# Node-type lookup packed two types to a 16-bit word, with half-width tables and a shift-and-mask unpacking on the vector engine

A Trainium2 kernel in raw Bass, reviewed for correctness before it was run.

## The reference

~~~python
import numpy as np
import jax
import jax.numpy as jnp
def _softmax(x, axis=-1):
    return jax.nn.softmax(x, axis=axis)
def _gelu(x):
    return jax.nn.gelu(x, approximate=True)
def _silu(x):
    return jax.nn.silu(x)
def _sigmoid(x):
    return jax.nn.sigmoid(x)
def _layernorm(x, axis=-1, eps=1e-05):
    m = jnp.mean(x, axis=axis, keepdims=True)
    v = jnp.var(x, axis=axis, keepdims=True)
    return (x - m) / jnp.sqrt(v + eps)
def _scatter_add(tgt, idx, src, axis=0):
    return tgt.at[idx].add(src)
def _segment_sum(src, seg, n):
    return jax.ops.segment_sum(src, seg, n)
kernel_name = 'mk_gnn_preln_d2_gnn_r64_6a6c5a'
def setup_inputs(seed: int=0):
    np.random.seed(seed)
    _w = jnp.asarray
    def _rec_inputs():
        import jax
        import jax.numpy as jnp
        _gk = jax.random.key(seed)
        x = -0.0007083 + 1.001 * jax.random.normal(jax.random.fold_in(_gk, 1), (100000, 48), jnp.float32)
        src = jax.random.randint(jax.random.fold_in(_gk, 2), (25000,), 0, 100000, jnp.int32)
        dst = jnp.minimum((100000 * jax.random.uniform(jax.random.fold_in(_gk, 3), (25000,)) ** 2.0).astype(jnp.int32), 99999)
        _o = jnp.argsort(dst, stable=True)
        src = src[_o]
        dst = dst[_o]
        edge_attr_40 = jax.random.uniform(jax.random.fold_in(_gk, 13), (25000, 40), jnp.float32, 0.0, 1)
        edge_type_8 = jax.random.randint(jax.random.fold_in(_gk, 15), (25000,), 0, 8, jnp.int32)
        edge_weight = jax.random.uniform(jax.random.fold_in(_gk, 16), (25000,), jnp.float32, 0.0, 6.99999)
        edge_weight1 = jax.random.uniform(jax.random.fold_in(_gk, 17), (25000, 1), jnp.float32, 0.0, 1)
        node_type_119 = jax.random.randint(jax.random.fold_in(_gk, 18), (100000,), 0, 119, jnp.int32)
        node_vec = jax.random.uniform(jax.random.fold_in(_gk, 19), (100000,), jnp.float32, 0.0, 1.49999)
        return (x, src, dst, edge_attr_40, edge_type_8, edge_weight, edge_weight1, node_type_119, node_vec)
    x, src, dst, edge_attr_40, edge_type_8, edge_weight, edge_weight1, node_type_119, node_vec = _rec_inputs()
    def _L0_gnn_setup():
        import jax, jax.numpy as jnp
        import numpy as np
        CUTOFF = 6.0
        LN_EPS = 1e-05
        key = jax.random.key(seed)
        ks = jax.random.split(key, 16)
        N, E, H, R, NEL, G = (50000, 12500, 48, 40, 119, 32)
        inp = {'h': jax.random.normal(ks[0], (N, H), jnp.float32), 'edge_index': jax.random.randint(ks[1], (2, E), 0, N, jnp.int64), 'edge_attr': jax.random.uniform(ks[2], (E, R), jnp.float32), 'distances': jax.random.uniform(ks[3], (E,), jnp.float32) * 7.0, 'atom_z': jax.random.randint(ks[4], (N,), 0, NEL, jnp.int64), 'node_mult': jax.random.uniform(ks[5], (N,), jnp.float32) + 0.5, 'batch': jnp.zeros((N,), jnp.int64), 'W1': jax.random.normal(ks[6], (H, R), jnp.float32) / np.sqrt(R), 'b1': jax.random.normal(ks[7], (H,), jnp.float32) * 0.01, 'W2': jax.random.normal(ks[8], (H, H), jnp.float32) / np.sqrt(H), 'b2': jax.random.normal(ks[9], (H,), jnp.float32) * 0.01, 'emb': jax.random.normal(ks[10], (NEL, G), jnp.float32) * 0.01, 'adaptW': jax.random.normal(ks[11], (G, G), jnp.float32) * 0.01, 'gamma': jnp.ones((H,), jnp.float32), 'beta': jnp.zeros((H,), jnp.float32)}
        return inp
    _L0_gnn_all = _L0_gnn_setup()
    _L0_gnn_in = {k: v for k, v in _L0_gnn_all.items() if k in ('W1', 'b1', 'W2', 'b2', 'emb', 'adaptW', 'gamma', 'beta')}
    del _L0_gnn_all
    def _L1_gnn_setup():
        import jax, jax.numpy as jnp
        import numpy as np
        N_NODES = 50000
        N_EDGES = 25000
        IN_FEAT = 48
        OUT_FEAT = 48
        NUM_RELS = 8
        key = jax.random.key(seed)
        ks = jax.random.split(key, 9)
        s1 = float(np.sqrt(2.0) * np.sqrt(6.0 / (IN_FEAT + IN_FEAT)))
        s2 = float(np.sqrt(2.0) * np.sqrt(6.0 / (IN_FEAT + OUT_FEAT)))
        return {'inputs': jax.random.normal(ks[0], (N_NODES, IN_FEAT), dtype=jnp.float32), 'norm': jax.random.uniform(ks[1], (N_EDGES, 1), dtype=jnp.float32), 'weight1': jax.random.uniform(ks[2], (NUM_RELS, IN_FEAT, IN_FEAT), jnp.float32, -s1, s1), 'weight2': jax.random.uniform(ks[3], (NUM_RELS, IN_FEAT, OUT_FEAT), jnp.float32, -s2, s2), 'bias1': jax.random.normal(ks[4], (IN_FEAT,), dtype=jnp.float32) * 0.1, 'bias2': jax.random.normal(ks[5], (OUT_FEAT,), dtype=jnp.float32) * 0.1, 'src': jax.random.randint(ks[6], (N_EDGES,), 0, N_NODES, dtype=jnp.int64) if jax.config.jax_enable_x64 else jax.random.randint(ks[6], (N_EDGES,), 0, N_NODES).astype(jnp.int32), 'dst': jax.random.randint(ks[7], (N_EDGES,), 0, N_NODES).astype(jnp.int32), 'rel_type': jax.random.randint(ks[8], (N_EDGES,), 0, NUM_RELS).astype(jnp.int32)}
    _L1_gnn_all = _L1_gnn_setup()
    _L1_gnn_in = {k: v for k, v in _L1_gnn_all.items() if k in ('weight1', 'weight2', 'bias1', 'bias2')}
    del _L1_gnn_all
    return {'x': x, 'src': src, 'dst': dst, 'edge_attr_40': edge_attr_40, 'edge_type_8': edge_type_8, 'edge_weight': edge_weight, 'edge_weight1': edge_weight1, 'node_type_119': node_type_119, 'node_vec': node_vec, 'L0_gnn_W1': _L0_gnn_in['W1'], 'L0_gnn_b1': _L0_gnn_in['b1'], 'L0_gnn_W2': _L0_gnn_in['W2'], 'L0_gnn_b2': _L0_gnn_in['b2'], 'L0_gnn_emb': _L0_gnn_in['emb'], 'L0_gnn_adaptW': _L0_gnn_in['adaptW'], 'L0_gnn_gamma': _L0_gnn_in['gamma'], 'L0_gnn_beta': _L0_gnn_in['beta'], 'L1_gnn_weight1': _L1_gnn_in['weight1'], 'L1_gnn_weight2': _L1_gnn_in['weight2'], 'L1_gnn_bias1': _L1_gnn_in['bias1'], 'L1_gnn_bias2': _L1_gnn_in['bias2']}
def reference(x, src, dst, edge_attr_40, edge_type_8, edge_weight, edge_weight1, node_type_119, node_vec, L0_gnn_W1, L0_gnn_b1, L0_gnn_W2, L0_gnn_b2, L0_gnn_emb, L0_gnn_adaptW, L0_gnn_gamma, L0_gnn_beta, L1_gnn_weight1, L1_gnn_weight2, L1_gnn_bias1, L1_gnn_bias2):
    import jax
    import jax.numpy as jnp
    def _L0_gnn_ref(h, edge_index, edge_attr, distances, atom_z, node_mult, batch, W1, b1, W2, b2, emb, adaptW, gamma, beta):
        import jax, jax.numpy as jnp
        import numpy as np
        CUTOFF = 6.0
        LN_EPS = 1e-05
        src, dst = (edge_index[0], edge_index[1])
        N = h.shape[0]
        gate = jax.nn.silu(edge_attr @ W1.T + b1) @ W2.T + b2
        ei = emb[atom_z[src]]
        ej = emb[atom_z[dst]]
        adapt_logit = jnp.sum(ei * (ej @ adaptW.T), axis=-1, keepdims=True)
        gate = gate + adapt_logit
        cw = jnp.where(distances < CUTOFF, 0.5 * (jnp.cos(jnp.pi * distances / CUTOFF) + 1.0), 0.0)
        mj = node_mult[dst]
        msg = gate * h[dst] * (cw * mj)[:, None]
        agg = jax.ops.segment_sum(msg, src, num_segments=N)
        tot = jax.ops.segment_sum(mj, src, num_segments=N)
        agg = agg / jnp.clip(tot, 1e-08, None)[:, None]
        x = h + agg
        mu = jnp.mean(x, axis=-1, keepdims=True)
        var = jnp.mean(jnp.square(x - mu), axis=-1, keepdims=True)
        return (x - mu) / jnp.sqrt(var + LN_EPS) * gamma + beta
    def _L1_gnn_ref(inputs, norm, weight1, weight2, bias1, bias2, src, dst, rel_type):
        import jax, jax.numpy as jnp
        import numpy as np
        N_NODES = 50000
        N_EDGES = 25000
        IN_FEAT = 48
        OUT_FEAT = 48
        NUM_RELS = 8
        h1 = jax.nn.relu(jnp.einsum('ni,rij->nrj', inputs, weight1) + bias1)
        h2 = jnp.einsum('nrj,rjo->nro', h1, weight2)
        msg = h2[src, rel_type] * norm
        agg = jax.ops.segment_sum(msg, dst, num_segments=inputs.shape[0])
        return jax.nn.relu(agg + bias2)
    edge_index = jnp.stack([src, dst])
    batch0 = jnp.zeros((100000,), jnp.int32)
    h = jnp.maximum(_layernorm(x, axis=-1), 0.0)
    x = x + _L0_gnn_ref(h, edge_index, edge_attr_40, edge_weight, node_type_119, node_vec, batch0, L0_gnn_W1, L0_gnn_b1, L0_gnn_W2, L0_gnn_b2, L0_gnn_emb, L0_gnn_adaptW, L0_gnn_gamma, L0_gnn_beta)
    h = jnp.maximum(_layernorm(x, axis=-1), 0.0)
    x = x + _L1_gnn_ref(h, edge_weight1, L1_gnn_weight1, L1_gnn_weight2, L1_gnn_bias1, L1_gnn_bias2, src, dst, edge_type_8)
    return x
_drawn_inputs = setup_inputs
def setup_inputs(seed=0):
    import zlib
    import numpy as np
    out = dict(_drawn_inputs(seed))
    spreads = {'L0_gnn_gamma': (1.0, 0.2), 'L0_gnn_beta': (0.0, 0.1)}
    factors = {'node_vec': 64.0,
     'L0_gnn_b1': 56.771,
     'L0_gnn_b2': 38.141,
     'L0_gnn_emb': 64.0,
     'L0_gnn_adaptW': 64.0,
     'L1_gnn_bias1': 5.931}
    for name, (base, spread) in spreads.items():
        noise = np.random.default_rng([zlib.crc32(name.encode()), seed]).standard_normal(out[name].shape)
        drawn = base * np.exp(spread * noise) if base else spread * noise
        out[name] = jnp.asarray(drawn.astype(out[name].dtype))
    for name, factor in factors.items():
        out[name] = (out[name] * factor).astype(out[name].dtype)
    return out
~~~

## The kernel before

This version passed the check below.

Parts that the change does not touch are left out, as marked.

~~~python
from contextlib import ExitStack
import concourse.bass as bass
from concourse import mybir
import numpy as np
F32 = mybir.dt.float32
I32 = mybir.dt.int32
BF16 = mybir.dt.bfloat16
ALU = mybir.AluOpType
ACT = mybir.ActivationFunctionType
AX_X = mybir.AxisListType.X
P = 128
N = 100000
E = 25000
H = 48
RAD = 40
NREL = 8
NTYPE = 119
GEMB = 32
CUTOFF = 6.0
EPS = 1e-5
TILES = 4
BE = TILES * P
NBLOCK = -(-E // BE)
COLS = NBLOCK * TILES
NR = 16
NP = NBLOCK * P * NR
NT = NP + TILES * P
NULL = N
assert NULL < NP
TW = H + 2
AW = H + 1
XW = 2 * AW
G = TILES + NR
LO = 2 * P
NHI = NP // LO
assert NHI * LO == NP
CW1 = NREL * H
KC = CW1 // P
OFF = -1.0e30
HALF = 64
PC = NR * H
HR = NR // 2
KEPT = PC + 2 * G
AHEAD = 34
ARRIVE = 8
LAG = 18
LAG1 = 4
AHEAD1 = 6
FIRST = 4
BEHIND = 2
STEPS = 14
PRERUN = FIRST + 2 * STEPS
T2S = 3
SKEW = 4
ROUNDS = NBLOCK + SKEW
assert SKEW % 2 == 0 and SKEW > T2S
FILLS = 14
RUN = 788
assert NT * XW % (FILLS * RUN) == 0
SLOTS = 4
RES = 38
POOL_SET = 15
CONSTS = 13
def place(t):
    return sum(P * (u + 1) for u in range(t))
WIN = place(TILES)
def build(nc, table, both, xt_in_dram, xn_in_dram, types, edge_src, edge_dst, src_rows, dst_rows, edge_feat, dist, norm, rel,
          w1t, b1, w2b, embt, adaptt, gamma, beta, rw1, rb1, rw2, rb2, out):
    agg0 = nc.dram_tensor("agg0", [2 * NT, AW], F32).ap()
    agg1 = nc.dram_tensor("agg1", [NT, H], F32).ap()
    kept = nc.dram_tensor("kept", [NBLOCK, P, KEPT], F32).ap()
    x_mid = nc.dram_tensor("x_mid", [NBLOCK, P, PC], F32).ap()
    low = nc.dram_tensor("low", [NBLOCK, BE], BF16).ap()
# ... lines 74 to 79 left out
    with ExitStack() as ctx:
        def sb(name, shape, dt=F32):
            return ctx.enter_context(nc.sbuf_tensor(name, shape, dt))
        def sem(name):
            return ctx.enter_context(nc.semaphore(name))
# ... lines 85 to 135 left out
        sums1 = ring_of(sb, LAG1, "sums1", [P, TILES, H])
        junk_l = t2[0][:, :, :].rearrange("p r w -> p (r w)")
        junk_q = t2[1][:, :, :].rearrange("p r w -> p (r w)")
        words = t2[2][:, :, :].rearrange("p r w -> p (r w)").bitcast(I32)
        types_in = words[:, 0:2 * NHI]
        src_in = words[0:NBLOCK, 2 * NHI:2 * NHI + BE]
        low_int = words[0:NBLOCK, 2 * NHI + BE:2 * NHI + 2 * BE]
        low_sb = kept_in[0][0:NBLOCK, 0:BE // 2].bitcast(BF16)
        with ExitStack() as stage_one:
            def sb1(name, shape, dt=F32):
                return stage_one.enter_context(nc.sbuf_tensor(name, shape, dt))
            centre = sb1("centre", [2 * H, 2 * H])
            iota_type = sb1("iota_type", [P, NTYPE])
            iota_hi = sb1("iota_hi", [P, NHI])
            iota_lo = sb1("iota_lo", [P, 2])
            bias_rows = sb1("bias_rows", [P, NR, H])
            half_pi = sb1("half_pi", [P, 1])
            w1t_sb = sb1("w1t_sb", [RAD, H])
            b1_sb = sb1("b1_sb", [P, 1])
            w2b_sb = sb1("w2b_sb", [P, H])
            embt_sb = sb1("embt_sb", [GEMB, NTYPE])
            adaptt_sb = sb1("adaptt_sb", [GEMB, GEMB])
            ada = sb1("ada", [GEMB, NTYPE])
            q_sb = sb1("q_sb", [NTYPE, NTYPE])
            dist_sb = sb1("dist_sb", [P, COLS])
            cw_a = sb1("cw_a", [P, COLS])
            cw_b = sb1("cw_b", [P, COLS])
            cw_all = sb1("cw_all", [P, COLS])
            key_all = sb1("key_all", [P, COLS], I32)
            turn0_all = sb1("turn0_all", [P, COLS])
            hi_int = sb1("hi_int", [P, COLS], I32)
            hi_all = sb1("hi_all", [P, COLS])
            zs_all = sb1("zs_all", [P, COLS])
            types_lo = sb1("types_lo", [P, 2, NHI], BF16)
            nodes = ring_of(sb1, AHEAD, "nodes", [P, TILES, TW])
            once = ring_of(sb1, LAG, "once", [P, TILES], I32)
            feat = pair_of(sb1, "feat", [RAD, BE])
            lows = pair_of(sb1, "lows", [P, BE], BF16)
            xt = pair_of(sb1, "xt", [P, NR // 2 * P])
            xn = pair_of(sb1, "xn", [P, HR * H])
            dsum = sb1("dsum", [P, HR])
            dc = sb1("dc", [P, HR, H])
            low_hot = sb1("low_hot", [P, 2, BE], BF16)
            rl = pair_of(sb1, "rl", [P, NR, H])
            sqd = pair_of(sb1, "sqd", [P, NR, H])
            kept_out = pair_of(sb1, "kept_out", [P, KEPT])
# ... lines 182 to 215 left out
        def psum(name, shape):
            return ctx.enter_context(nc.psum_tensor(name, shape, F32))
        ps_t = psum("ps_t", [P, 512])
        ps_m = psum("ps_m", [P, 512])
        ps_qs = psum("ps_qs", [P, 2, 512])
        ps_q, ps_s = ps_qs[:, 0, :], ps_qs[:, 1, :]
        ps_flat = ps_qs[:, :, :].rearrange("p a n -> p (a n)")
        v = ps_flat[:, 0:G * H].rearrange("p (r h) -> p r h", h=H)
        ktot = ps_flat[:, G * H:G * H + G]
        yrstd = ps_flat[:, G * H + G:G * H + 2 * G]
        ps_sums1 = ps_m[:, BE // 2:BE // 2 + TILES * H]
        ps_k = pair_of(psum, "ps_k", [P, 2, 512])
        ps_c = ps_k[0]
        ps_l = [ps_k[1][:, a, 0:NHI] for a in range(2)]
        ps_h1 = ps_m[0:H, :]
        ps_gate = ps_s[:, BE // 2:BE // 2 + TILES * H]
        nodes_in = ring_of(sem, ARRIVE, "nodes_in")
        rows_in = pair_of(sem, "rows_in")
        feat_in = pair_of(sem, "feat_in")
        lows_in = pair_of(sem, "lows_in")
        xt_in = pair_of(sem, "xt_in")
        xn_in = pair_of(sem, "xn_in")
        kept_stored = pair_of(sem, "kept_stored")
        chunk_in = ring_of(sem, T2S, "chunk_in")
        ends_in = ring_of(sem, T2S, "ends_in")
        kept_got = ring_of(sem, T2S, "kept_got")
        x_stored = pair_of(sem, "x_stored")
        last_in = ring_of(sem, SLOTS, "last_in")
        out_stored = ring_of(sem, SLOTS, "out_stored")
        names = ("idx_in consts_in types_in_done src_in_done rw1_in rb1_in wide_set agg1_set low_stored added0 added1 "
                 "pool_set vec_set act_set pe_set keys_set low_set "
                 "low_hot_done low_done zsel_done onehot_done turned_t_done onehot_t_done q_done logit_done "
                 "xsum_done ec_done ecsq_done var_e_done var_d_done std_done c_done rl_done sqd_done "
                 "dsum_done dc_done rsum_done pc_done same_done turned_done once_done coef_done rstd_done coef_r_done hdst_done "
                 "h1_done gate_in_done gate_done glog_done raw_done msum_done msg_done weight_done sums_done "
                 "sums_copied "
                 "asum_done ac_done asq_done arl_done avar_done arsum_done astd_done apc_done "
                 "tot_done rtot_done ktot_done u_done y_done ysq_done yssq_done yvar_done ystd_done yrstd_done ynrm_done "
                 "ygam_done x2_done x2b_done stat_done cen_done sq_done evar_done estd_done erstd_done rel_done "
                 "h2_done h2t_done h2t_copied k0_done k1_done k2_done relu0_done relu1_done relu2_done m1_done m1_copied "
                 "m1t_done msg1_done same1_done turned1_done once1_done sums1_done sums1_copied "
                 "x_beta_done out_done").split()
        S = {n: sem(n) for n in names}
        def need(eng, semaphore, value):
# ... lines 260 to 269 left out
        def _(sp):
# ... lines 271 to 288 left out
            sp.dma_start(src_all[:, :], edge_src).then_inc(S["idx_in"], 16)
            sp.dma_start(types_in[:, :], types).then_inc(S["types_in_done"], 16)
            load_xt(0)
            load_rows(0)
# ... lines 293 to 340 left out
            sp.wait_ge(kept_stored[1], 16 * uses(NBLOCK - 2, 2))
            sp.wait_ge(S["added0"], 16 * COLS)
            def load_wide(i):
                s = i % T2S
# ... lines 345 to 374 left out
            for b in range(SLOTS):
                load_mid(b)
            sp.wait_ge(S["added1"], 16 * COLS)
            for b in range(NBLOCK):
                s = b % SLOTS
# ... lines 380 to 386 left out
        def _(pool):
# ... lines 388 to 394 left out
            def gather_tile(b, t):
                s = b % AHEAD
                c = b * TILES + t
                if t == 0:
                    need(pool, nodes_in[b % ARRIVE], 16 * TILES * (b // ARRIVE))
                pool.indirect_dma_start(nodes[s][:, t, :], None, table,
                                        bass.IndirectOffsetOnAxis(ap=dst_all[:, c:c + 1], axis=0)).then_inc(nodes_in[b % ARRIVE], 16)
            nc.gpsimd.memset(ident[:, :], 0.0).then_inc(S["pool_set"], 1)
            nc.gpsimd.memset(upto[:, :], 1.0).then_inc(S["pool_set"], 1)
            nc.gpsimd.memset(centre[:, :], -1.0 / H).then_inc(S["pool_set"], 1)
            nc.gpsimd.iota(iota_lo[:, :], pattern=[[P, 2]], base=0, channel_multiplier=1,
                           allow_small_or_imprecise_dtypes=True).then_inc(S["pool_set"], 1)
            pool.wait_ge(S["idx_in"], 32)
            gather(0)
            nc.gpsimd.iota(iota_hi[:, :], pattern=[[1, NHI]], base=0, channel_multiplier=0,
                           allow_small_or_imprecise_dtypes=True).then_inc(S["pool_set"], 1)
            nc.gpsimd.iota(iota_type[:, :], pattern=[[1, NTYPE]], base=0, channel_multiplier=0,
                           allow_small_or_imprecise_dtypes=True).then_inc(S["pool_set"], 1)
            nc.gpsimd.iota(iota_rel[:, :], pattern=[[1, NREL]], base=0, channel_multiplier=0,
                           allow_small_or_imprecise_dtypes=True).then_inc(S["pool_set"], 1)
            nc.gpsimd.iota(turn0_all[:, :], pattern=[[0, NBLOCK], [2 * P, TILES]], base=2 * NP + 1, channel_multiplier=2,
                           allow_small_or_imprecise_dtypes=True).then_inc(S["pool_set"], 1)
            nc.gpsimd.iota(turn1_all[:, :], pattern=[[0, NBLOCK], [P, TILES]], base=NP, channel_multiplier=1,
                           allow_small_or_imprecise_dtypes=True).then_inc(S["pool_set"], 1)
            nc.gpsimd.memset(gate_in[0][:, :], 1.0).then_inc(S["pool_set"], 1)
            nc.gpsimd.memset(gate_in[1][:, :], 1.0).then_inc(S["pool_set"], 1)
            nc.gpsimd.memset(half_pi[:, :], float(np.pi / 2)).then_inc(S["pool_set"], 1)
            nc.gpsimd.memset(eps[:, :], EPS).then_inc(S["pool_set"], 1)
            nc.gpsimd.memset(eps_sq[:, :], EPS * EPS).then_inc(S["pool_set"], 1)
            nc.gpsimd.memset(rw1_sb[:, :], OFF).then_inc(S["pool_set"], 1)
            pool.wait_ge(S["pool_set"], POOL_SET)
            nc.gpsimd.affine_select(out=ident[:, :], in_=ident[:, :], compare_op=ALU.not_equal, fill=1.0, base=0,
                                    pattern=[[-1, P]], channel_multiplier=1).then_inc(S["pool_set"], 1)
            nc.gpsimd.affine_select(out=upto[:, BE - P:BE], in_=upto[:, BE - P:BE], compare_op=ALU.is_ge, fill=0.0,
                                    base=0, pattern=[[-1, P]], channel_multiplier=1).then_inc(S["pool_set"], 1)
            nc.gpsimd.affine_select(out=centre[:, 0:H], in_=centre[:, 0:H], compare_op=ALU.is_ge, fill=0.0, base=H - 1,
                                    pattern=[[0, H]], channel_multiplier=-1).then_inc(S["pool_set"], 1)
            nc.gpsimd.affine_select(out=centre[:, H:2 * H], in_=centre[:, H:2 * H], compare_op=ALU.is_ge, fill=0.0, base=-H,
                                    pattern=[[0, H]], channel_multiplier=1).then_inc(S["pool_set"], 1)
            nc.gpsimd.memset(rw2_sb[:, :, :], 0.0).then_inc(S["pool_set"], 1)
            nc.gpsimd.memset(h2[:, :, :], 0.0).then_inc(S["pool_set"], 1)
            def add0(b, t):
                c = b * TILES + t
                if t == 0:
                    need(pool, S["added0"], 16 * c)
                pool.indirect_dma_start(agg0, bass.IndirectOffsetOnAxis(ap=once[b % LAG][:, t:t + 1], axis=0),
                                        sums[b % LAG][:, t, :], None, compute_op=ALU.add).then_inc(S["added0"], 16)
            for b in range(1, FIRST):
                gather(b)
            for step in range(STEPS):
                pool.wait_ge(S["onehot_done"], step + 1)
                gather(FIRST + 2 * step)
                pool.wait_ge(S["pc_done"], step + 1)
                gather(FIRST + 2 * step + 1)
            pool.wait_ge(S["wide_set"], 16 * FILLS)
            for b in range(NBLOCK):
# ... lines 451 to 454 left out
                for c in range(PRERUN * TILES + BEHIND * b, PRERUN * TILES + BEHIND * (b + 1)):
                    if c < COLS:
                        if c % TILES == 0:
                            room(c // TILES)
                        gather_tile(c // TILES, c % TILES)
            pool.wait_ge(S["added0"], 16 * COLS)
            def gather_wide(b, t):
                c = b * TILES + t
# ... lines 463 to 466 left out
            def add1(b, t):
# ... lines 468 to 472 left out
                pool.indirect_dma_start(agg1, bass.IndirectOffsetOnAxis(ap=once1[b % LAG1][:, t:t + 1], axis=0),
                                        sums1[b % LAG1][:, t, :], None, compute_op=ALU.add).then_inc(S["added1"], 16)
            for b in range(AHEAD1):
                for t in range(TILES):
                    gather_wide(b, t)
            pool.wait_ge(S["agg1_set"], 16 * (NBLOCK + 1))
            for b in range(NBLOCK):
                for t in range(TILES):
                    add1(b, t)
                if b + AHEAD1 < NBLOCK:
                    for t in range(TILES):
                        gather_wide(b + AHEAD1, t)
            pool.wait_ge(S["added1"], 16 * COLS)
        @blk.tensor
        def _(pe):
            mm = nc.tensor.matmul
            pe.wait_ge(S["consts_in"], 16 * CONSTS)
            mm(ps_t[0:GEMB, 0:NTYPE], adaptt_sb[:, :], embt_sb[:, :], start=True, stop=True).then_inc(S["pe_set"], 1)
            pe.wait_ge(S["vec_set"], 1)
            mm(ps_q[0:NTYPE, 0:NTYPE], ada[:, :], embt_sb[:, :], start=True, stop=True).then_inc(S["pe_set"], 1)
            pe.wait_ge(S["pool_set"], POOL_SET + 6)
            pe.wait_ge(S["vec_set"], 4)
            def centred(c):
# ... lines 496 to 498 left out
                for q in range(HR // 2):
                    last = mm(ps_c[:, 0, q * 2 * H:(q + 1) * 2 * H], xt[c % 2][0:2 * H, q * P:(q + 1) * P], centre[:, :],
                              start=True, stop=True)
                last.then_inc(S["c_done"], 1)
            def lookup(b, t):
                if t == 0:
                    pe.wait_ge(S["low_hot_done"], b + 1)
                need(pe, S["zsel_done"], b * TILES + t - 1)
                mm(ps_l[t % 2], low_hot[:, 0, t * P:(t + 1) * P], types_lo[:, 0, :], start=True, stop=False)
                mm(ps_l[t % 2], low_hot[:, 1, t * P:(t + 1) * P], types_lo[:, 1, :], start=False,
                   stop=True).then_inc(S["low_done"], 1)
            def h1(b):
                pe.wait_ge(feat_in[b % 2], 16 * uses(b, 2))
# ... lines 512 to 531 left out
            for b in range(NBLOCK):
                if b + 1 < NBLOCK:
                    lookup(b + 1, 0)
                    lookup(b + 1, 1)
                pe.wait_ge(S["onehot_done"], b + 1)
                need(pe, S["onehot_t_done"], b)
                for t in range(TILES):
                    last = nc.tensor.transpose(ps_t[0:NTYPE, t * P:(t + 1) * P], onehot[:, t, :], ident[:, :])
                last.then_inc(S["turned_t_done"], 1)
                if b > 0:
                    sums0(b - 1)
                pe.wait_ge(S["onehot_t_done"], b + 1)
                need(pe, S["logit_done"], b)
                for t in range(TILES):
                    last = mm(ps_q[:, t * NTYPE:(t + 1) * NTYPE], onehot_t[:, t * P:(t + 1) * P], q_sb[:, :], start=True, stop=True)
                last.then_inc(S["q_done"], 1)
                if b + 1 < NBLOCK:
                    lookup(b + 1, 2)
# ... lines 550 to 552 left out
                for t in range(TILES):
                    last = mm(ps_gate[:, t * H:(t + 1) * H], gate_in[b % 2][0:H + 1, t * P:(t + 1) * P], w2b_sb[0:H + 1, :],
                              start=True, stop=True)
                last.then_inc(S["gate_done"], 1)
                if b + 1 < NBLOCK:
                    h1(b + 1)
# ... lines 559 to 562 left out
            for b in range(2, NBLOCK + 3):
# ... lines 564 to 598 left out
                if e < NBLOCK:
                    need(pe, S["m1_copied"], e)
                    for k in range(KC):
                        pe.wait_ge(S[f"relu{k}_done"], e + 1)
                        for h in range(2):
                            last = mm(ps_m[HALF * h:HALF * (h + 1), 0:BE // 2], rw2_sb[:, k, :], hid1[:, k, h, :],
                                      start=(k == 0), stop=(k == KC - 1))
                    last.then_inc(S["m1_done"], 1)
        @blk.scalar
        def _(act):
            A = nc.scalar.activation
            act.wait_ge(S["pool_set"], POOL_SET)
            act.wait_ge(S["vec_set"], 5)
            A(cw_b[:, :], cw_a[:, :], ACT.Sin, bias=half_pi[:, :], scale=-float(np.pi) / CUTOFF).then_inc(S["act_set"], 1)
            act.wait_ge(S["consts_in"], 16 * CONSTS)
            def hidden(c):
# ... lines 615 to 633 left out
            for b in range(NBLOCK):
# ... lines 635 to 639 left out
                A(ecsq[:, :, :], ec[:, :, :], ACT.Square).then_inc(S["ecsq_done"], 1)
                act.wait_ge(S["turned_t_done"], b + 1)
                need(act, S["q_done"], b)
                nc.scalar.copy(onehot_t[:, :], ps_t[0:NTYPE, :]).then_inc(S["onehot_t_done"], 1)
                if b > 0:
                    sums0_copy(b - 1)
# ... lines 646 to 653 left out
            for b in range(-1, ROUNDS):
# ... lines 655 to 662 left out
                if 0 <= g < NBLOCK:
                    act.wait_ge(S["m1t_done"], g + 1)
                    need(act, S["sums1_done"], g)
                    for t in range(TILES):
                        c = g * TILES + t
                        last = A(msg1[:, t, :], ps_t[:, BE // 2 + t * HALF:BE // 2 + t * HALF + H], ACT.Copy, scale=norm_all[:, c:c + 1])
                    last.then_inc(S["msg1_done"], 1)
                if a < NBLOCK:
                    act.wait_ge(S["ac_done"], a + 1)
# ... lines 672 to 675 left out
                if 0 <= f < NBLOCK:
                    act.wait_ge(S["k0_done"], f + 1)
                    need(act, S["m1_done"], f)
                    A(hid1[:, 0, :, :], ps_k[0][:, :, 0:BE // 2], ACT.Relu).then_inc(S["relu0_done"], 1)
                if 0 <= e < NBLOCK:
                    act.wait_ge(S["cen_done"], e + 1)
                    need(act, S["evar_done"], e)
                    A(sq[:, :, :], cen[:, :, :], ACT.Square).then_inc(S["sq_done"], 1)
                if 0 <= f < NBLOCK:
                    act.wait_ge(S["k1_done"], f + 1)
                    A(hid1[:, 1, :, :], ps_k[1][:, :, 0:BE // 2], ACT.Relu).then_inc(S["relu1_done"], 1)
                    act.wait_ge(S["k2_done"], f + 1)
                    A(hid1[:, 2, :, :], ps_k[0][:, :, 0:BE // 2], ACT.Relu).then_inc(S["relu2_done"], 1)
                if 0 <= b:
                    act.wait_ge(S["y_done"], b + 1)
# ... lines 691 to 706 left out
                if 0 <= e < NBLOCK:
                    act.wait_ge(S["erstd_done"], e + 1)
                    need(act, S["h2t_done"], e)
                    for t in range(TILES):
                        last = A(h2[:, t, 0:H], cen[:, t, :], ACT.Relu, scale=erstd[:, t:t + 1])
                    last.then_inc(S["h2_done"], 1)
                if 0 <= f < NBLOCK:
                    act.wait_ge(S["m1_done"], f + 1)
# ... lines 715 to 725 left out
        @blk.vector
        def _(dve):
            V = nc.vector
            def cols(a, n):
                return a.unsqueeze(2).to_broadcast([P, a.shape[1], n])
            def each(a, n):
                return a.unsqueeze(1).to_broadcast([P, n, a.shape[1]])
            dve.wait_ge(S["src_in_done"], 16)
            V.tensor_scalar(low_int[:, :], src_in[:, :], LO - 1, None, ALU.bitwise_and).then_inc(S["low_set"], 1)
            dve.wait_ge(S["low_set"], 1)
            V.tensor_copy(low_sb[:, :], low_int[:, :]).then_inc(S["low_set"], 1)
            dve.wait_ge(S["types_in_done"], 16)
            V.tensor_copy(types_lo[:, :, :].rearrange("p k n -> p (k n)"), types_in[:, :])
            dve.wait_ge(S["idx_in"], 32)
            V.tensor_scalar(hi_int[:, :], src_all[:, :], 8, None, ALU.logical_shift_right).then_inc(S["keys_set"], 1)
            V.tensor_scalar(key_all[:, :], src_all[:, :], 2.0, 1.0, ALU.mult, ALU.add).then_inc(S["keys_set"], 1)
            dve.wait_ge(S["keys_set"], 2)
            V.tensor_copy(hi_all[:, :], hi_int[:, :]).then_inc(S["keys_set"], 1)
            dve.wait_ge(S["pool_set"], POOL_SET)
            V.tensor_tensor(turn0_all[:, :], turn0_all[:, :], key_all[:, :], ALU.subtract).then_inc(S["keys_set"], 1)
            V.tensor_tensor(turn1_all[:, :], turn1_all[:, :], dst_all[:, :], ALU.subtract).then_inc(S["keys_set"], 1)
            dve.wait_ge(S["consts_in"], 16 * CONSTS)
            dve.wait_ge(S["pe_set"], 1)
            V.tensor_copy(ada[:, :], ps_t[0:GEMB, 0:NTYPE]).then_inc(S["vec_set"], 1)
            dve.wait_ge(S["pe_set"], 2)
            V.tensor_copy(q_sb[:, :], ps_q[0:NTYPE, 0:NTYPE]).then_inc(S["vec_set"], 1)
            V.tensor_copy(bias_rows[:, :, :], each(rb2_b[:, :], NR)).then_inc(S["vec_set"], 1)
            dve.wait_ge(S["pool_set"], POOL_SET + 4)
            V.tensor_tensor(centre[:, :], centre[:, :], ident[0:2 * H, 0:2 * H], ALU.add).then_inc(S["vec_set"], 1)
            V.tensor_scalar(cw_all[:, :], dist_sb[:, :], -1.0, CUTOFF, ALU.mult, ALU.min).then_inc(S["act_set"], 1)
            V.tensor_scalar(cw_b[:, :], dist_sb[:, :], CUTOFF, None, ALU.min).then_inc(S["act_set"], 1)
            dve.wait_ge(S["act_set"], 2)
            V.tensor_tensor(cw_a[:, :], cw_all[:, :], cw_b[:, :], ALU.max).then_inc(S["vec_set"], 1)
            def low_masks(b):
                dve.wait_ge(lows_in[b % 2], 16 * uses(b, 2))
                need(dve, S["low_done"], b * TILES)
                for k in range(2):
                    last = V.tensor_scalar(low_hot[:, k, :], lows[b % 2][:, :], iota_lo[:, k:k + 1], None, ALU.is_equal)
                last.then_inc(S["low_hot_done"], 1)
            def type_of(b, t):
                c = b * TILES + t
                dve.wait_ge(S["low_done"], c + 1)
                V.scalar_tensor_tensor(out=junk_l[:, t * NHI:(t + 1) * NHI], in0=iota_hi[:, :], scalar=hi_all[:, c:c + 1], in1=ps_l[t % 2],
                                       op0=ALU.is_equal, op1=ALU.mult, accum_out=zs_all[:, c:c + 1]).then_inc(S["zsel_done"], 1)
            dve.wait_ge(S["keys_set"], 5)
            low_masks(0)
            for t in range(TILES):
                type_of(0, t)
            dve.wait_ge(S["act_set"], 3)
            V.tensor_scalar(cw_a[:, :], cw_b[:, :], 1.0, 0.5, ALU.add, ALU.mult).then_inc(S["act_set"], 1)
            dve.wait_ge(S["act_set"], 4)
            V.scalar_tensor_tensor(out=cw_all[:, :], in0=dist_sb[:, :], scalar=CUTOFF, in1=cw_a[:, :],
                                   op0=ALU.is_lt, op1=ALU.mult).then_inc(S["act_set"], 1)
            dve.wait_ge(S["act_set"], 5)
            dve.wait_ge(S["pool_set"], POOL_SET + 6)
            def same_up_to(b, keys, counts, t0=0, t1=TILES):
                for t in range(t0, t1):
# ... lines 783 to 791 left out
            def dense_centre(c):
# ... lines 793 to 795 left out
                V.scalar_tensor_tensor(out=dc[:, :, :], in0=cols(dsum[:, :], H), scalar=-1.0 / H,
                                       in1=xn[c % 2][:, :].rearrange("p (r f) -> p r f", f=H), op0=ALU.mult, op1=ALU.add).then_inc(S["dc_done"], 1)
            dense_sum(0)
            dense_centre(0)
            for b in range(NBLOCK):
                s = b % 2
                at = b * TILES
                node = nodes[b % AHEAD]
                if b + 1 < NBLOCK:
                    low_masks(b + 1)
                dve.wait_ge(nodes_in[b % ARRIVE], 16 * TILES * uses(b, ARRIVE))
                need(dve, S["turned_t_done"], b)
                V.tensor_tensor(onehot[:, :, :], each(iota_type[:, :], TILES),
                                node[:, :, H + 1:H + 2].bitcast(I32).to_broadcast([P, TILES, NTYPE]),
                                ALU.is_equal).then_inc(S["onehot_done"], 1)
                V.tensor_reduce(xsum[:, :], node[:, :, 0:H], AX_X, ALU.add).then_inc(S["xsum_done"], 1)
                dve.wait_ge(rows_in[s], 16 * uses(b, 2))
                need(dve, S["sums_done"], b - 1)
                same_up_to(b, src_all, ahead, 0, 2)
                same_up_to(b, src_all, ahead, 2, 3)
                dve.wait_ge(S["xsum_done"], b + 1)
                need(dve, S["ecsq_done"], b)
                V.scalar_tensor_tensor(out=ec[:, :, :], in0=cols(xsum[:, :], H), scalar=-1.0 / H, in1=node[:, :, 0:H], op0=ALU.mult,
                                       op1=ALU.add).then_inc(S["ec_done"], 1)
                same_up_to(b, src_all, ahead, 3, 4).then_inc(S["same_done"], 1)
                if b + 1 < NBLOCK:
                    dense_sum(b + 1)
                dve.wait_ge(S["sqd_done"], b + 1)
                need(dve, kept_stored[s], 16 * (b // 2))
                V.tensor_reduce(kept_out[s][:, PC + G + TILES:KEPT], sqd[s][:, :, :], AX_X, ALU.add).then_inc(S["var_d_done"], 1)
                dve.wait_ge(S["ecsq_done"], b + 1)
                V.tensor_reduce(kept_out[s][:, PC + G:PC + G + TILES], ecsq[:, :, :], AX_X, ALU.add).then_inc(S["var_e_done"], 1)
                dve.wait_ge(S["same_done"], b + 1)
                V.scalar_tensor_tensor(out=turned[:, :], in0=ahead[:, :], scalar=1.0, in1=turn0_all[:, at:at + TILES], op0=ALU.is_gt,
                                       op1=ALU.mult).then_inc(S["turned_done"], 1)
                V.tensor_tensor(coef[:, :], node[:, :, H:H + 1].rearrange("p t o -> p (t o)"), cw_all[:, at:at + TILES],
                                ALU.mult).then_inc(S["coef_done"], 1)
                dve.wait_ge(S["rl_done"], b + 1)
                V.tensor_reduce(rsum[:, :], rl[s][:, :, :], AX_X, ALU.add).then_inc(S["rsum_done"], 1)
                dve.wait_ge(S["turned_done"], b + 1)
                need(dve, S["added0"], 16 * TILES * (b - LAG + 1))
                V.tensor_tensor(once[b % LAG][:, :], key_all[:, at:at + TILES], turned[:, :], ALU.add).then_inc(S["once_done"], 1)
                if b + 1 < NBLOCK:
                    type_of(b + 1, 0)
                    type_of(b + 1, 1)
                    dense_centre(b + 1)
                dve.wait_ge(S["rsum_done"], b + 1)
                V.scalar_tensor_tensor(out=kept_out[s][:, 0:PC].rearrange("p (r f) -> p r f", r=NR), in0=cols(rsum[:, :], H),
                                       scalar=-1.0 / H, in1=rl[s][:, :, :], op0=ALU.mult, op1=ALU.add).then_inc(S["pc_done"], 1)
                dve.wait_ge(S["std_done"], b + 1)
                V.reciprocal(rstd[:, :], kept_out[s][:, PC:PC + TILES]).then_inc(S["rstd_done"], 1)
                dve.wait_ge(S["q_done"], b + 1)
                dve.wait_ge(S["zsel_done"], (b + 1) * TILES)
                for t in range(TILES):
                    last = V.scalar_tensor_tensor(out=junk_q[:, t * NTYPE:(t + 1) * NTYPE], in0=iota_type[:, :],
                                                  scalar=zs_all[:, at + t:at + t + 1],
                                                  in1=ps_q[:, t * NTYPE:(t + 1) * NTYPE], op0=ALU.is_equal, op1=ALU.mult,
                                                  accum_out=logit[:, t:t + 1])
                last.then_inc(S["logit_done"], 1)
                dve.wait_ge(S["rstd_done"], b + 1)
                dve.wait_ge(S["coef_done"], b + 1)
                V.tensor_tensor(coef_r[:, :], coef[:, :], rstd[:, :], ALU.mult).then_inc(S["coef_r_done"], 1)
                if b + 1 < NBLOCK:
                    type_of(b + 1, 2)
                    type_of(b + 1, 3)
                dve.wait_ge(S["logit_done"], b + 1)
                dve.wait_ge(S["gate_done"], b + 1)
                V.tensor_tensor(glog[:, :, :], ps_gate.rearrange("p (t h) -> p t h", h=H), cols(logit[:, :], H), ALU.add).then_inc(S["glog_done"], 1)
                dve.wait_ge(S["coef_r_done"], b + 1)
                V.scalar_tensor_tensor(out=hdst[:, :, :], in0=ec[:, :, :], scalar=0.0, in1=cols(coef_r[:, :], H), op0=ALU.max,
                                       op1=ALU.mult).then_inc(S["hdst_done"], 1)
                dve.wait_ge(S["hdst_done"], b + 1)
                dve.wait_ge(S["glog_done"], b + 1)
                V.tensor_tensor(raw[:, :, :], glog[:, :, :], hdst[:, :, :], ALU.mult).then_inc(S["raw_done"], 1)
                dve.wait_ge(S["raw_done"], b + 1)
                V.tensor_reduce(msum[:, :], raw[:, :, :], AX_X, ALU.add).then_inc(S["msum_done"], 1)
# ... lines 872 to 876 left out
            ST, ES = S2 + PC, S2 + PC + G
            for b in range(-1, ROUNDS):
# ... lines 879 to 889 left out
                if yes:
                    if dense:
                        dve.wait_ge(chunk_in[b % T2S], 16 * chunk_uses(b))
                    V.tensor_scalar(tot[:, r], on[:, r, XW - 1:XW].rearrange("p r o -> p (r o)"), 1e-8, None, ALU.max).then_inc(S["tot_done"], 1)
                if a < NBLOCK:
                    dve.wait_ge(ends_in[a % T2S], 16 * TILES * uses(a, T2S))
# ... lines 896 to 902 left out
                if yes:
# ... lines 904 to 906 left out
                    if edges:
                        dve.wait_ge(S["astd_done"], b + 1)
                    V.tensor_tensor(ktot[:, r], rtot[:, r], kin[:, ST:ST + G][:, r], ALU.mult).then_inc(S["ktot_done"], 1)
                if a < NBLOCK:
                    dve.wait_ge(S["asum_done"], a + 1)
                    need(dve, S["arl_done"], a)
                    V.scalar_tensor_tensor(out=ac[:, :, :], in0=cols(asum[:, :], H), scalar=-1.0 / H, in1=on_a[:, 0:TILES, 0:H],
                                           op0=ALU.mult, op1=ALU.add).then_inc(S["ac_done"], 1)
                if yes:
                    dve.wait_ge(S["ktot_done"], b + 1)
                    need(dve, S["x2_done"], b)
                    V.tensor_tensor(v[:, r, :], on[:, r, AW:AW + H], cols(ktot[:, r], H), ALU.mult).then_inc(S["u_done"], 1)
                if 0 <= e < NBLOCK:
                    dve.wait_ge(S["stat_done"], e + 1)
# ... lines 921 to 950 left out
                if 0 <= d < NBLOCK:
                    dve.wait_ge(S["same1_done"], d + 1)
                    V.scalar_tensor_tensor(out=turned1[:, :], in0=ahead1[:, :], scalar=1.0, in1=turn1_all[:, d * TILES:(d + 1) * TILES],
                                           op0=ALU.is_gt, op1=ALU.mult).then_inc(S["turned1_done"], 1)
                if yes:
                    dve.wait_ge(S["yssq_done"], b + 1)
# ... lines 957 to 961 left out
                if a < NBLOCK:
                    dve.wait_ge(S["arsum_done"], a + 1)
                    V.scalar_tensor_tensor(out=kin_a[:, 0:S2].rearrange("p (t f) -> p t f", f=H), in0=cols(arsum[:, :], H),
                                           scalar=-1.0 / H, in1=arl[:, :, :], op0=ALU.mult, op1=ALU.add).then_inc(S["apc_done"], 1)
                if 0 <= e < NBLOCK:
                    dve.wait_ge(S["estd_done"], e + 1)
# ... lines 968 to 972 left out
                if yes:
                    dve.wait_ge(S["ystd_done"], b + 1)
                    V.reciprocal(yrstd[:, r], ystd[:, r]).then_inc(S["yrstd_done"], 1)
                    dve.wait_ge(S["yrstd_done"], b + 1)
                    V.tensor_tensor(v[:, r, :], y[:, r, :], cols(yrstd[:, r], H), ALU.mult).then_inc(S["ynrm_done"], 1)
                    dve.wait_ge(S["ynrm_done"], b + 1)
                    V.tensor_tensor(v[:, r, :], v[:, r, :], each(gamma_b[:, :], n), ALU.mult).then_inc(S["ygam_done"], 1)
                    dve.wait_ge(S["ygam_done"], b + 1)
                    if 0 <= c < NBLOCK - RES:
                        need(dve, x_stored[c % 2], 16 * (c // 2))
                    V.tensor_tensor(dest[:, r, :], v[:, r, :], on[:, r, 0:H], ALU.add).then_inc(S["x2_done"], 1)
                if edges:
                    dve.wait_ge(S["x2_done"], b + 1)
                    V.tensor_tensor(x2b[:, :, :], dest[:, 0:TILES, :], each(beta_b[:, :], TILES), ALU.add).then_inc(S["x2b_done"], 1)
            for b in range(NBLOCK):
                s = b % SLOTS
# ... lines 989 to 998 left out
def kernel(**inputs):
# ... lines 1000 to 1050 left out
    for name, v in arrays.items():
        v = np.ascontiguousarray(v)
        given[f"in_{name}"] = v
        aps.append(nc.dram_tensor(f"in_{name}", v.shape, mybir.dt.from_np(v.dtype), kind="ExternalInput").ap())
    out = nc.dram_tensor("out_0", (NP, H), F32, kind="ExternalOutput").ap()
# ... lines 1056 to 1059 left out
~~~

## The change

The lookup of each edge source's node type multiplies one-hot rows by a table of `NHI` = 392 bf16 columns and then selects one column on the vector engine. The change packs the types for `hi` and `hi + NPK` into the exponent and mantissa bits of one bf16 word, each biased by `ZBASE` so that the word is always a normal number. Matmul and selection then cover only `NPK` = 196 columns. The selected fp32 word is shifted right by 16 or 23 and masked to seven bits, and the result is compared with `iota_type[:, ZBASE:]`. Two result tiles now fit the halves of one PSUM bank.

~~~diff
--- before.py
+++ after.py
@@ -3,8 +3,9 @@
 from concourse import mybir
 import numpy as np
 F32 = mybir.dt.float32
 I32 = mybir.dt.int32
+U16 = mybir.dt.uint16
 BF16 = mybir.dt.bfloat16
 ALU = mybir.AluOpType
 ACT = mybir.ActivationFunctionType
 AX_X = mybir.AxisListType.X
@@ -33,8 +34,12 @@
 G = TILES + NR
 LO = 2 * P
 NHI = NP // LO
 assert NHI * LO == NP
+NPK = NHI // 2
+assert NPK * 2 == NHI
+ZBASE = 8
+assert NTYPE + ZBASE <= P
 CW1 = NREL * H
 KC = CW1 // P
 OFF = -1.0e30
 HALF = 64
@@ -144,10 +149,10 @@
         with ExitStack() as stage_one:
             def sb1(name, shape, dt=F32):
                 return stage_one.enter_context(nc.sbuf_tensor(name, shape, dt))
             centre = sb1("centre", [2 * H, 2 * H])
-            iota_type = sb1("iota_type", [P, NTYPE])
-            iota_hi = sb1("iota_hi", [P, NHI])
+            iota_type = sb1("iota_type", [P, ZBASE + NTYPE])
+            iota_hi = sb1("iota_hi", [P, NPK])
             iota_lo = sb1("iota_lo", [P, 2])
             bias_rows = sb1("bias_rows", [P, NR, H])
             half_pi = sb1("half_pi", [P, 1])
             w1t_sb = sb1("w1t_sb", [RAD, H])
@@ -163,11 +168,16 @@
             cw_all = sb1("cw_all", [P, COLS])
             key_all = sb1("key_all", [P, COLS], I32)
             turn0_all = sb1("turn0_all", [P, COLS])
             hi_int = sb1("hi_int", [P, COLS], I32)
+            upper = sb1("upper", [P, COLS])
+            shift_all = sb1("shift_all", [P, COLS], I32)
             hi_all = sb1("hi_all", [P, COLS])
             zs_all = sb1("zs_all", [P, COLS])
-            types_lo = sb1("types_lo", [P, 2, NHI], BF16)
+            zs_bits = sb1("zs_bits", [P, TILES], I32)
+            zs_now = sb1("zs_now", [P, TILES], I32)
+            types_lo = sb1("types_lo", [P, 2, NPK], BF16)
+            types_two = sb1("types_two", [P, 2, NPK], I32)
             nodes = ring_of(sb1, AHEAD, "nodes", [P, TILES, TW])
             once = ring_of(sb1, LAG, "once", [P, TILES], I32)
             feat = pair_of(sb1, "feat", [RAD, BE])
             lows = pair_of(sb1, "lows", [P, BE], BF16)
@@ -225,9 +235,9 @@
         yrstd = ps_flat[:, G * H + G:G * H + 2 * G]
         ps_sums1 = ps_m[:, BE // 2:BE // 2 + TILES * H]
         ps_k = pair_of(psum, "ps_k", [P, 2, 512])
         ps_c = ps_k[0]
-        ps_l = [ps_k[1][:, a, 0:NHI] for a in range(2)]
+        ps_l = [ps_k[1][:, 0, a * BE // 2:a * BE // 2 + NPK] for a in range(2)]
         ps_h1 = ps_m[0:H, :]
         ps_gate = ps_s[:, BE // 2:BE // 2 + TILES * H]
         nodes_in = ring_of(sem, ARRIVE, "nodes_in")
         rows_in = pair_of(sem, "rows_in")
@@ -243,9 +253,9 @@
         last_in = ring_of(sem, SLOTS, "last_in")
         out_stored = ring_of(sem, SLOTS, "out_stored")
         names = ("idx_in consts_in types_in_done src_in_done rw1_in rb1_in wide_set agg1_set low_stored added0 added1 "
                  "pool_set vec_set act_set pe_set keys_set low_set "
-                 "low_hot_done low_done zsel_done onehot_done turned_t_done onehot_t_done q_done logit_done "
+                 "low_hot_done low_done zsel_done zshift_done zs_done types_set onehot_done turned_t_done onehot_t_done q_done logit_done "
                  "xsum_done ec_done ecsq_done var_e_done var_d_done std_done c_done rl_done sqd_done "
                  "dsum_done dc_done rsum_done pc_done same_done turned_done once_done coef_done rstd_done coef_r_done hdst_done "
                  "h1_done gate_in_done gate_done glog_done raw_done msum_done msg_done weight_done sums_done "
                  "sums_copied "
@@ -405,11 +415,11 @@
             nc.gpsimd.iota(iota_lo[:, :], pattern=[[P, 2]], base=0, channel_multiplier=1,
                            allow_small_or_imprecise_dtypes=True).then_inc(S["pool_set"], 1)
             pool.wait_ge(S["idx_in"], 32)
             gather(0)
-            nc.gpsimd.iota(iota_hi[:, :], pattern=[[1, NHI]], base=0, channel_multiplier=0,
+            nc.gpsimd.iota(iota_hi[:, :], pattern=[[1, NPK]], base=0, channel_multiplier=0,
                            allow_small_or_imprecise_dtypes=True).then_inc(S["pool_set"], 1)
-            nc.gpsimd.iota(iota_type[:, :], pattern=[[1, NTYPE]], base=0, channel_multiplier=0,
+            nc.gpsimd.iota(iota_type[:, :], pattern=[[1, ZBASE + NTYPE]], base=0, channel_multiplier=0,
                            allow_small_or_imprecise_dtypes=True).then_inc(S["pool_set"], 1)
             nc.gpsimd.iota(iota_rel[:, :], pattern=[[1, NREL]], base=0, channel_multiplier=0,
                            allow_small_or_imprecise_dtypes=True).then_inc(S["pool_set"], 1)
             nc.gpsimd.iota(turn0_all[:, :], pattern=[[0, NBLOCK], [2 * P, TILES]], base=2 * NP + 1, channel_multiplier=2,
@@ -734,14 +744,23 @@
             V.tensor_scalar(low_int[:, :], src_in[:, :], LO - 1, None, ALU.bitwise_and).then_inc(S["low_set"], 1)
             dve.wait_ge(S["low_set"], 1)
             V.tensor_copy(low_sb[:, :], low_int[:, :]).then_inc(S["low_set"], 1)
             dve.wait_ge(S["types_in_done"], 16)
-            V.tensor_copy(types_lo[:, :, :].rearrange("p k n -> p (k n)"), types_in[:, :])
+            of_two = types_in[:, :].rearrange("p (k two n) -> p k two n", k=2, two=2)
+            V.scalar_tensor_tensor(out=types_two[:, :, :], in0=of_two[:, :, 1, :], scalar=float(P), in1=of_two[:, :, 0, :],
+                                   op0=ALU.mult, op1=ALU.add).then_inc(S["types_set"], 1)
+            dve.wait_ge(S["types_set"], 1)
+            V.tensor_scalar(types_lo[:, :, :].rearrange("p k n -> p (k n)").bitcast(U16),
+                            types_two[:, :, :].rearrange("p k n -> p (k n)"), float(ZBASE * P + ZBASE), None, ALU.add)
             dve.wait_ge(S["idx_in"], 32)
             V.tensor_scalar(hi_int[:, :], src_all[:, :], 8, None, ALU.logical_shift_right).then_inc(S["keys_set"], 1)
             V.tensor_scalar(key_all[:, :], src_all[:, :], 2.0, 1.0, ALU.mult, ALU.add).then_inc(S["keys_set"], 1)
             dve.wait_ge(S["keys_set"], 2)
-            V.tensor_copy(hi_all[:, :], hi_int[:, :]).then_inc(S["keys_set"], 1)
+            V.tensor_scalar(upper[:, :], hi_int[:, :], float(NPK), None, ALU.is_ge).then_inc(S["keys_set"], 1)
+            dve.wait_ge(S["keys_set"], 3)
+            V.scalar_tensor_tensor(out=hi_all[:, :], in0=upper[:, :], scalar=-float(NPK), in1=hi_int[:, :], op0=ALU.mult,
+                                   op1=ALU.add).then_inc(S["keys_set"], 1)
+            V.tensor_scalar(shift_all[:, :], upper[:, :], 7.0, 16.0, ALU.mult, ALU.add).then_inc(S["keys_set"], 1)
             dve.wait_ge(S["pool_set"], POOL_SET)
             V.tensor_tensor(turn0_all[:, :], turn0_all[:, :], key_all[:, :], ALU.subtract).then_inc(S["keys_set"], 1)
             V.tensor_tensor(turn1_all[:, :], turn1_all[:, :], dst_all[:, :], ALU.subtract).then_inc(S["keys_set"], 1)
             dve.wait_ge(S["consts_in"], 16 * CONSTS)
@@ -764,11 +783,11 @@
                 last.then_inc(S["low_hot_done"], 1)
             def type_of(b, t):
                 c = b * TILES + t
                 dve.wait_ge(S["low_done"], c + 1)
-                V.scalar_tensor_tensor(out=junk_l[:, t * NHI:(t + 1) * NHI], in0=iota_hi[:, :], scalar=hi_all[:, c:c + 1], in1=ps_l[t % 2],
+                V.scalar_tensor_tensor(out=junk_l[:, t * NPK:(t + 1) * NPK], in0=iota_hi[:, :], scalar=hi_all[:, c:c + 1], in1=ps_l[t % 2],
                                        op0=ALU.is_equal, op1=ALU.mult, accum_out=zs_all[:, c:c + 1]).then_inc(S["zsel_done"], 1)
-            dve.wait_ge(S["keys_set"], 5)
+            dve.wait_ge(S["keys_set"], 7)
             low_masks(0)
             for t in range(TILES):
                 type_of(0, t)
             dve.wait_ge(S["act_set"], 3)
@@ -804,9 +823,9 @@
                 if b + 1 < NBLOCK:
                     low_masks(b + 1)
                 dve.wait_ge(nodes_in[b % ARRIVE], 16 * TILES * uses(b, ARRIVE))
                 need(dve, S["turned_t_done"], b)
-                V.tensor_tensor(onehot[:, :, :], each(iota_type[:, :], TILES),
+                V.tensor_tensor(onehot[:, :, :], each(iota_type[:, 0:NTYPE], TILES),
                                 node[:, :, H + 1:H + 2].bitcast(I32).to_broadcast([P, TILES, NTYPE]),
                                 ALU.is_equal).then_inc(S["onehot_done"], 1)
                 V.tensor_reduce(xsum[:, :], node[:, :, 0:H], AX_X, ALU.add).then_inc(S["xsum_done"], 1)
                 dve.wait_ge(rows_in[s], 16 * uses(b, 2))
@@ -829,13 +848,19 @@
                 V.scalar_tensor_tensor(out=turned[:, :], in0=ahead[:, :], scalar=1.0, in1=turn0_all[:, at:at + TILES], op0=ALU.is_gt,
                                        op1=ALU.mult).then_inc(S["turned_done"], 1)
                 V.tensor_tensor(coef[:, :], node[:, :, H:H + 1].rearrange("p t o -> p (t o)"), cw_all[:, at:at + TILES],
                                 ALU.mult).then_inc(S["coef_done"], 1)
+                dve.wait_ge(S["zsel_done"], (b + 1) * TILES)
+                V.tensor_tensor(zs_bits[:, :], zs_all[:, at:at + TILES].bitcast(I32), shift_all[:, at:at + TILES],
+                                ALU.logical_shift_right).then_inc(S["zshift_done"], 1)
                 dve.wait_ge(S["rl_done"], b + 1)
                 V.tensor_reduce(rsum[:, :], rl[s][:, :, :], AX_X, ALU.add).then_inc(S["rsum_done"], 1)
                 dve.wait_ge(S["turned_done"], b + 1)
                 need(dve, S["added0"], 16 * TILES * (b - LAG + 1))
                 V.tensor_tensor(once[b % LAG][:, :], key_all[:, at:at + TILES], turned[:, :], ALU.add).then_inc(S["once_done"], 1)
+                dve.wait_ge(S["zshift_done"], b + 1)
+                need(dve, S["logit_done"], b)
+                V.tensor_scalar(zs_now[:, :], zs_bits[:, :], P - 1, None, ALU.bitwise_and).then_inc(S["zs_done"], 1)
                 if b + 1 < NBLOCK:
                     type_of(b + 1, 0)
                     type_of(b + 1, 1)
                     dense_centre(b + 1)
@@ -844,12 +869,12 @@
                                        scalar=-1.0 / H, in1=rl[s][:, :, :], op0=ALU.mult, op1=ALU.add).then_inc(S["pc_done"], 1)
                 dve.wait_ge(S["std_done"], b + 1)
                 V.reciprocal(rstd[:, :], kept_out[s][:, PC:PC + TILES]).then_inc(S["rstd_done"], 1)
                 dve.wait_ge(S["q_done"], b + 1)
-                dve.wait_ge(S["zsel_done"], (b + 1) * TILES)
+                dve.wait_ge(S["zs_done"], b + 1)
                 for t in range(TILES):
-                    last = V.scalar_tensor_tensor(out=junk_q[:, t * NTYPE:(t + 1) * NTYPE], in0=iota_type[:, :],
-                                                  scalar=zs_all[:, at + t:at + t + 1],
+                    last = V.scalar_tensor_tensor(out=junk_q[:, t * NTYPE:(t + 1) * NTYPE], in0=iota_type[:, ZBASE:],
+                                                  scalar=zs_now[:, t:t + 1],
                                                   in1=ps_q[:, t * NTYPE:(t + 1) * NTYPE], op0=ALU.is_equal, op1=ALU.mult,
                                                   accum_out=logit[:, t:t + 1])
                 last.then_inc(S["logit_done"], 1)
                 dve.wait_ge(S["rstd_done"], b + 1)
~~~

## The check

The check is the build for the chip, then a run in the instruction-level simulator with its race detector on. The run must end, and the outputs must be finite and agree with the reference within bounds. The ways it can end:

A. it passes
B. a data race: two accesses to the same memory (SBUF, PSUM or DRAM) that nothing orders, a PSUM bank conflict among them
C. a semaphore race: a wait that different increments can meet, or an increment or clear that is not ordered with a wait and can change what the wait sees
D. deadlock or hang: instructions wait on each other for ever, whether the build finds the cycle, the simulator stops, or the run times out
E. NaN or inf turns up in an output or on the way
F. wrong values: finite, but they differ from the reference by more than the check allows
G. a read of memory that was never written or still holds another tile's data, or an access out of bounds
H. the build refuses the kernel: no space, an operand or instruction that the hardware rules do not allow, or a check of the builder such as low-precision accumulation
I. the chip stops the program with an error

## The review, before the run

**Packing and numerics.** The word is `(t1+8)*128 + (t0+8)`, at most 126*128+126 = 16254.
- The sign bit is 0, the exponent field is 8..126 and the mantissa is 8..126. Every word is therefore a finite normal bf16, and the smallest is about 2^-119.
- One-hot products add only zeros, so PSUM holds the word exactly in the top 16 bits of the fp32 value. The multiply by 0 or 1 and the `accum_out` sum keep it exact.
- A shift by 16 and a mask of 127 gives t0+8. A shift by 23 gives the exponent, t1+8. `iota_type[:, ZBASE:]` runs 8..126 over 119 columns, so the match is right.

**Halves.** `of_two` splits each k group into `hi < 196` and `hi >= 196`. `upper`, `hi_all` and `shift_all` follow the same split. This is safe.

**Dtypes.** `types_two` is int32 and goes through an fp32 add to uint16, which is exact. The shift has int32 on both inputs and its output. The mask has the same form as `low_int`. Page "VectorE: DVE Perf Modes" of the Trainium skill allows a per-partition scalar of any 1-, 2- or 4-byte dtype, so the int32 `zs_now` scalar is legal.

**Counts.** `keys_set` receives hi_int, key_all (2), upper (3), hi_all, shift_all (5), turn0, turn1 (7). The waits 2, 3 and 7 match, and all increments come from one engine. `types_set` is 1 against 1.

**zs_bits and zs_now.**
- Each read after a write has its wait (`zshift_done`, `zs_done`, both `b + 1`).
- Reuse of `zs_bits` follows the previous trip's `zs_done` wait. Reuse of `zs_now` has `need(dve, S["logit_done"], b)`.
- The earlier `zsel_done` wait is met by `type_of` calls already issued, so it adds no cycle.

**Space.** Stage one grows by about 1.6 KiB per partition. The resident tiles of stage two are probably the larger peak.

**PSUM, the least trusted place.** `ps_l` was `ps_k[1][:, a, 0:NHI]`, with one bank for each parity. It is now `ps_k[1][:, 0, a * BE // 2:a * BE // 2 + NPK]`, columns 0..195 and 256..451 of the same 2 KiB bank.

The guard in `lookup` was not changed: `need(pe, S["zsel_done"], b * TILES + t - 1)`. It lets lookup(b, t) start once type_of(b, t-2) has finished, which is a double-buffer rule. It says nothing about type_of(b, t-1), which reads the other half.

- Block 0: `low_done` = 1 releases type_of(0,0) to read columns 0..195. lookup(0,1) needs only `zsel_done` >= 0, so TensorE may write columns 256..451 of that bank at the same time.
- Steady state: lookup(b+1, 2) needs `zsel_done` >= 4(b+1)+1, which type_of(b+1,0) supplies. The next vector instruction is type_of(b+1,1), reading the other half while TensorE writes. No semaphore orders this pair.

The columns are disjoint, so values do not mix. A new `start=True` clears bits, not the data of the finished group. The bank is still shared by a TensorE write and a VectorE read on the same partitions. Page "PSUM — Partial Sum Buffer" says such a pair collides even at disjoint columns and must be guarded per bank and quadrant. Two banks, or a guard of `b * TILES + t`, would order it; the second would also need the issue order checked. The pair is unordered in the program, so a detector that works by bank should report it early, at block 0 or soon after.

What remains is whether the detector judges PSUM by bank or by bytes. By bytes, no other fault was found and the kernel would pass.

Chances: A 0.20, B 0.70, C 0.01, D 0.01, E 0.01, F 0.03, G 0.01, H 0.02, I 0.01.

Forecast: B

## The result

The version failed with a data race.

~~~text
PsumBankConflict: PSUM bank conflict (core 0): DVE READ(ps_k_1) and the earlier PE WRITE(ps_k_1) both use PSUM bank 6, partitions 0-31, and nothing orders them: the earlier instruction is PE instruction #7 and engine DVE is only synchronized with PE instructions through #5. Two engines may not access one 2048-byte PSUM bank within the same 32-partition quadrant at the same time, reads included and whether or not their bytes overlap (here partitions 0-127 on PE and 0-127 on DVE): the bank is one single-ported RAM per partition and the hardware does not arbitrate. On trn2 the NEFF runs to completion and NRT reports TRAINIUM_NC_ERROR_TYPE_PSUM_COLLISION (NRT_EXEC_COMPLETED_WITH_ERR, code 1004), a colliding read can return corrupted data and a colliding Activation or DVE write is mostly dropped; measured for every pairing of a PE write, an Activation read or write and a DVE read or write in one block, clean across quadrants and across banks. Order the two with a semaphore wait, or put them on different banks. (neuron-cc's scheduler fences such pairs, in a pass concourse does not run; Tile serializes the accesses to each PSUM bank.)
Prior Instruction I-4086 :  PE Matmult out=[dt.float32@ps_k_1_set+256:[[1024, 128], [1, 196]]] in=[dt.bfloat16@types_lo_set+196:[[392, 128], [1, 196]], dt.bfloat16@low_hot_set+640:[[1024, 128], [1, 128]]] start_tensor_calc=False stop_tensor_calc=True tile_size=(128, 128) tile_position=(0, 0)  update:S[low_done]++1
Current Instruction I-12805 : DVE TensorScalarPtr wait:S[low_done]>=1 out=[dt.float32@t2_0_set:[[1960, 128], [1, 196]], dt.float32@zs_all_set:[[196, 128], [1, 1]]] in=[dt.float32@iota_hi_set:[[196, 128], [1, 196]], dt.float32@hi_all_set:[[196, 128], [1, 1]], dt.float32@ps_k_1_set:[[1024, 128], [1, 196]]] op0=AluOpType.is_equal reverse0=False op1=AluOpType.mult reverse1=False apply_transpose=False is_tensor_scalar_addr=False is_scalar_tensor_tensor=True is_tensor_tensor_scan=False negate_second_output=False  update:S[zsel_done]++1
~~~

## The repair

A later version passed the same check. Against the failing version:

~~~diff
--- before.py
+++ after.py
@@ -230,19 +230,19 @@
         ps_qs = psum("ps_qs", [P, 2, 512])
         ps_q, ps_s = ps_qs[:, 0, :], ps_qs[:, 1, :]
         ps_flat = ps_qs[:, :, :].rearrange("p a n -> p (a n)")
         v = ps_flat[:, 0:G * H].rearrange("p (r h) -> p r h", h=H)
         ktot = ps_flat[:, G * H:G * H + G]
         yrstd = ps_flat[:, G * H + G:G * H + 2 * G]
         ps_sums1 = ps_m[:, BE // 2:BE // 2 + TILES * H]
         ps_k = pair_of(psum, "ps_k", [P, 2, 512])
         ps_c = ps_k[0]
-        ps_l = [ps_k[1][:, 0, a * BE // 2:a * BE // 2 + NPK] for a in range(2)]
+        ps_l = [ps_k[1][:, a, 0:NPK] for a in range(2)]
         ps_h1 = ps_m[0:H, :]
         ps_gate = ps_s[:, BE // 2:BE // 2 + TILES * H]
         nodes_in = ring_of(sem, ARRIVE, "nodes_in")
         rows_in = pair_of(sem, "rows_in")
         feat_in = pair_of(sem, "feat_in")
         lows_in = pair_of(sem, "lows_in")
         xt_in = pair_of(sem, "xt_in")
         xn_in = pair_of(sem, "xn_in")
         kept_stored = pair_of(sem, "kept_stored")
~~~

## Why

**The line.** The old buffer was `ps_l = [ps_k[1][:, a, 0:NHI] for a in range(2)]`. `ps_k` tiles have shape `[P, 2, 512]` in fp32, so index `a` steps 512 × 4 = 2048 bytes, which is one whole PSUM bank. Even and odd `t` therefore had a bank each.

The new line is `ps_l = [ps_k[1][:, 0, a * BE // 2:a * BE // 2 + NPK] for a in range(2)]`. `BE` is 512, so the two halves are columns 0..195 and 256..451, or bytes 0..783 and 1024..1807. Both lie in one bank, the tool's bank 6.

**The guard that stayed.** `lookup` still has `need(pe, S["zsel_done"], b * TILES + t - 1)`. With c = b·TILES + t, it lets lookup c start once c − 1 selections are done, so the last one covered is c − 2. That selection is the previous reader of the same half. It does not cover selection c − 1, which reads the other half. With two banks that was the intended overlap. With one bank the same unordered pair is a bank conflict.

**How the message comes about.**
- The vector instruction waits for `S[low_done]>=1`. Its `hi_all_set` and `zs_all_set` operands have no column offset, so c + 1 = 1 and it is `type_of(0, 0)`. It reads `ps_k_1_set` from column 0.
- The matmul writes `ps_k_1_set+256`, the odd half. Its operand `low_hot_set+640` is 512 + 128, so k = 1 and t = 1. It carries `start_tensor_calc=False`, the second matmul of a lookup.
- `low_done` is raised once per lookup, by its second matmul. A wait for 1 therefore synchronises DVE with lookup(0, 0), the tool's "#5". The next two matmuls, #6 and #7, are lookup(0, 1), and #7 is the one reported.
- lookup(0, 1) needs `zsel_done` >= 0·4 + 1 − 1 = 0, so nothing holds it back until `type_of(0, 0)` has read. `type_of(0, 0)` waits for no more than `low_done` 1, so nothing holds it back until lookup(0, 1) has finished either.

Within this pair neither access waits for the other. Both use partitions 0-127 of the bank, so every quadrant is shared.

**The repair.** It changes one line, to `ps_l = [ps_k[1][:, a, 0:NPK] for a in range(2)]`. The odd half moves back to the second bank of `ps_k[1]`. The unchanged guard is then exact again: lookup c rewrites the bank that selection c − 2 read, and it waits for that selection. Lookup c and selection c − 1 use different banks. This removes the conflict itself and does not merely silence the checker. The width `NPK` is kept, so the saving in matmul columns and selection length stays.

**What has nothing to do with it.** The packing with `ZBASE`, `types_two`, `upper`, `shift_all`, `zs_bits`, `zs_now`, the new semaphores and the raised `keys_set` wait are identical in the repaired version, which passed.

**What is not settled.** Keeping one bank and raising the guard to `b * TILES + t` would order each lookup after the previous selection (not run). PE issues lookup(b+1, 0) and lookup(b+1, 1) ahead of the transposes of block b. Whether that order could then stall for ever depends on lines left out. The run stopped at the first conflict, so later trips of the failing version were never judged.

## On a chip

It can do harm on a chip. The page "PSUM — Partial Sum Buffer" of the Trainium skill reports that a TensorE write overlapping a VectorE access to the same bank and quadrant raises the collision error, disjoint columns included, and that colliding reads mostly return wrong data. Here that can mean wrong node types and a run that ends with status 1004 when the two accesses overlap in time, which the code allows but does not force.

## The review in hindsight

The forecast was right, and so was the place. The deciding step was to set the new `ps_l` slices beside the unchanged guard: "It says nothing about type_of(b, t-1), which reads the other half." Putting in block 0 then gave exactly the pair the tool reported: "lookup(0,1) needs only `zsel_done` >= 0", against `type_of(0,0)` released by `low_done` = 1.

One doubt was left open that could have been closed. The review kept 0.20 for a pass because "What remains is whether the detector judges PSUM by bank or by bytes." The description of the check already counts a PSUM bank conflict as a data race, and the page the review named guards by bank and quadrant. Together they left little room for a detector that goes by bytes.

The review's findings on the packing, the `keys_set` counts and the reuse of `zs_bits` and `zs_now` are borne out: the repaired version keeps all of those lines and passed.

## What to carry to other kernels

When two PSUM buffers are narrowed or moved, recompute which 2048-byte bank each one falls in; disjoint columns of one bank are not separate buffers when two engines use them. A double-buffer guard that waits for the reader two steps back does not order the writer against the reader one step back; when both buffers share a bank and quadrant, that pair needs an order of its own. When a change touches the slices but not the semaphore waits, put the first trip's numbers into those waits and list which writer and reader may run together.
